# A second buffer slot for the outer layer-norm statistics in the pipelined layer-2 node phase

A Trainium2 kernel in raw Bass, reviewed for correctness before it was run.

## The reference

~~~python
import numpy as np
import jax
import jax.numpy as jnp
def _softmax(x, axis=-1):
    return jax.nn.softmax(x, axis=axis)
def _gelu(x):
    return jax.nn.gelu(x, approximate=True)
def _silu(x):
    return jax.nn.silu(x)
def _sigmoid(x):
    return jax.nn.sigmoid(x)
def _layernorm(x, axis=-1, eps=1e-05):
    m = jnp.mean(x, axis=axis, keepdims=True)
    v = jnp.var(x, axis=axis, keepdims=True)
    return (x - m) / jnp.sqrt(v + eps)
def _scatter_add(tgt, idx, src, axis=0):
    return tgt.at[idx].add(src)
def _segment_sum(src, seg, n):
    return jax.ops.segment_sum(src, seg, n)
kernel_name = 'mk_gnn_resnorm_d4_gnn_r8_462daf'
def setup_inputs(seed: int=0):
    np.random.seed(seed)
    _w = jnp.asarray
    def _rec_inputs():
        import jax
        import jax.numpy as jnp
        _gk = jax.random.key(seed)
        x = -0.000202 + 1 * jax.random.normal(jax.random.fold_in(_gk, 1), (6250, 128), jnp.float32)
        src = jax.random.randint(jax.random.fold_in(_gk, 2), (100000,), 0, 6250, jnp.int32)
        dst = jnp.minimum((6250 * jax.random.uniform(jax.random.fold_in(_gk, 3), (100000,)) ** 2.0).astype(jnp.int32), 49999)
        _o = jnp.argsort(dst, stable=True)
        src = src[_o]
        dst = dst[_o]
        edge_attr_64 = 0.000189758 + 1.00013 * jax.random.normal(jax.random.fold_in(_gk, 12), (100000, 64), jnp.float32)
        edge_weight = jax.random.uniform(jax.random.fold_in(_gk, 14), (100000,), jnp.float32, 0.0, 1)
        return (x, src, dst, edge_attr_64, edge_weight)
    x, src, dst, edge_attr_64, edge_weight = _rec_inputs()
    def _L0_gnn_setup():
        import jax, jax.numpy as jnp
        import numpy as np
        N_NODES = 6250
        key = jax.random.key(seed)
        k1, k2, k3, k4 = jax.random.split(key, 4)
        features = jax.random.normal(k1, (N_NODES, 128), dtype=jnp.float32)
        edge_weight = jax.random.uniform(k2, (100000,), dtype=jnp.float32)
        edge_src = jax.random.randint(k3, (100000,), 0, N_NODES, dtype=jnp.int64)
        edge_dst = jax.random.randint(k4, (100000,), 0, N_NODES, dtype=jnp.int64)
        return {'features': features, 'edge_weight': edge_weight, 'edge_src': edge_src, 'edge_dst': edge_dst}
    _L0_gnn_all = _L0_gnn_setup()
    _L0_gnn_in = {k: v for k, v in _L0_gnn_all.items() if k in ()}
    del _L0_gnn_all
    def _L1_gnn_setup():
        import jax, jax.numpy as jnp
        import numpy as np
        N, E, D = (6250, 100000, 128)
        H, C = (8, 16)
        NEG_SLOPE = 0.15
        def _layernorm(x, g, b, eps=1e-05):
            mu = jnp.mean(x, axis=-1, keepdims=True)
            var = jnp.mean(jnp.square(x - mu), axis=-1, keepdims=True)
            return (x - mu) * jax.lax.rsqrt(var + eps) * g + b
        key = jax.random.key(seed)
        ks = jax.random.split(key, 8)
        x = jax.random.normal(ks[0], (N, D), dtype=jnp.float32)
        edge_index = jax.random.randint(ks[1], (2, E), 0, N, dtype=jnp.int32)
        s = 1.0 / np.sqrt(D)
        return {'x': x, 'edge_index': edge_index, 'ln_g': jnp.ones((D,), jnp.float32), 'ln_b': jnp.zeros((D,), jnp.float32), 'W_l': jax.random.normal(ks[2], (D, H * C), jnp.float32) * s, 'b_l': jnp.zeros((H * C,), jnp.float32), 'W_r': jax.random.normal(ks[3], (D, H * C), jnp.float32) * s, 'b_r': jnp.zeros((H * C,), jnp.float32), 'att': jax.random.normal(ks[4], (H, C), jnp.float32) * (1.0 / np.sqrt(C)), 'bias': jnp.zeros((H * C,), jnp.float32)}
    _L1_gnn_all = _L1_gnn_setup()
    _L1_gnn_in = {k: v for k, v in _L1_gnn_all.items() if k in ('ln_g', 'ln_b', 'W_l', 'b_l', 'W_r', 'b_r', 'att', 'bias')}
    del _L1_gnn_all
    def _L2_gnn_setup():
        import jax, jax.numpy as jnp
        import numpy as np
        N_NODES = 6250
        N_EDGES = 100000
        HIDDEN = 128
        REL = 64
        def _layer_norm(x, gamma, beta, eps=1e-05):
            mu = jnp.mean(x, axis=-1, keepdims=True)
            var = jnp.mean(jnp.square(x - mu), axis=-1, keepdims=True)
            return (x - mu) * jax.lax.rsqrt(var + eps) * gamma + beta
        key = jax.random.key(seed)
        ks = jax.random.split(key, 12)
        s = lambda fan_in: 1.0 / np.sqrt(fan_in)
        inp = {'node_states': jax.random.normal(ks[0], (N_NODES, HIDDEN), dtype=jnp.float32), 'edge_index': jax.random.randint(ks[1], (2, N_EDGES), 0, N_NODES, dtype=jnp.int64), 'edge_rel_emb': jax.random.normal(ks[2], (N_EDGES, REL), dtype=jnp.float32), 'W1': jax.random.uniform(ks[3], (2 * HIDDEN + REL, HIDDEN), jnp.float32, -s(2 * HIDDEN + REL), s(2 * HIDDEN + REL)), 'b1': jax.random.uniform(ks[4], (HIDDEN,), jnp.float32, -s(2 * HIDDEN + REL), s(2 * HIDDEN + REL)), 'W2': jax.random.uniform(ks[5], (HIDDEN, HIDDEN), jnp.float32, -s(HIDDEN), s(HIDDEN)), 'b2': jax.random.uniform(ks[6], (HIDDEN,), jnp.float32, -s(HIDDEN), s(HIDDEN)), 'Wn': jax.random.uniform(ks[7], (HIDDEN, HIDDEN), jnp.float32, -s(HIDDEN), s(HIDDEN)), 'bn': jax.random.uniform(ks[8], (HIDDEN,), jnp.float32, -s(HIDDEN), s(HIDDEN)), 'gamma': jnp.ones((HIDDEN,), jnp.float32), 'beta': jnp.zeros((HIDDEN,), jnp.float32)}
        return inp
    _L2_gnn_all = _L2_gnn_setup()
    _L2_gnn_in = {k: v for k, v in _L2_gnn_all.items() if k in ('W1', 'b1', 'W2', 'b2', 'Wn', 'bn', 'gamma', 'beta')}
    del _L2_gnn_all
    def _L3_gnn_setup():
        import jax, jax.numpy as jnp
        import numpy as np
        N = 6250
        E = 100000
        D = 128
        OUT = 128
        def _elu5(x):
            return jnp.where(x > 0, x, 5.0 * jnp.expm1(x))
        key = jax.random.key(seed)
        ks = jax.random.split(key, 12)
        s = 1.0 / np.sqrt(D)
        return {'feat': jax.random.normal(ks[0], (N, D), dtype=jnp.float32), 'src': jax.random.randint(ks[1], (E,), 0, N, dtype=jnp.int32), 'dst': jax.random.randint(ks[2], (E,), 0, N, dtype=jnp.int32), 'w_self': jax.random.normal(ks[3], (D, OUT), dtype=jnp.float32) * s, 'b_self': jnp.zeros((OUT,), dtype=jnp.float32), 'w_neigh': jax.random.normal(ks[4], (D, OUT), dtype=jnp.float32) * s, 'b_neigh': jnp.zeros((OUT,), dtype=jnp.float32), 'w_id': jax.random.normal(ks[5], (D, OUT), dtype=jnp.float32) * s, 'b_id': jnp.zeros((OUT,), dtype=jnp.float32), 'a_low': jax.random.normal(ks[6], (OUT, 1), dtype=jnp.float32) * s, 'ab_low': jnp.zeros((1,), dtype=jnp.float32), 'a_high': jax.random.normal(ks[7], (OUT, 1), dtype=jnp.float32) * s, 'ab_high': jnp.zeros((1,), dtype=jnp.float32), 'a_id': jax.random.normal(ks[8], (OUT, 1), dtype=jnp.float32) * s, 'ab_id': jnp.zeros((1,), dtype=jnp.float32)}
    _L3_gnn_all = _L3_gnn_setup()
    _L3_gnn_in = {k: v for k, v in _L3_gnn_all.items() if k in ('w_self', 'b_self', 'w_neigh', 'b_neigh', 'w_id', 'b_id', 'a_low', 'ab_low', 'a_high', 'ab_high', 'a_id', 'ab_id')}
    del _L3_gnn_all
    return {'x': x, 'src': src, 'dst': dst, 'edge_attr_64': edge_attr_64, 'edge_weight': edge_weight, 'L1_gnn_ln_g': _L1_gnn_in['ln_g'], 'L1_gnn_ln_b': _L1_gnn_in['ln_b'], 'L1_gnn_W_l': _L1_gnn_in['W_l'], 'L1_gnn_b_l': _L1_gnn_in['b_l'], 'L1_gnn_W_r': _L1_gnn_in['W_r'], 'L1_gnn_b_r': _L1_gnn_in['b_r'], 'L1_gnn_att': _L1_gnn_in['att'], 'L1_gnn_bias': _L1_gnn_in['bias'], 'L2_gnn_W1': _L2_gnn_in['W1'], 'L2_gnn_b1': _L2_gnn_in['b1'], 'L2_gnn_W2': _L2_gnn_in['W2'], 'L2_gnn_b2': _L2_gnn_in['b2'], 'L2_gnn_Wn': _L2_gnn_in['Wn'], 'L2_gnn_bn': _L2_gnn_in['bn'], 'L2_gnn_gamma': _L2_gnn_in['gamma'], 'L2_gnn_beta': _L2_gnn_in['beta'], 'L3_gnn_w_self': _L3_gnn_in['w_self'], 'L3_gnn_b_self': _L3_gnn_in['b_self'], 'L3_gnn_w_neigh': _L3_gnn_in['w_neigh'], 'L3_gnn_b_neigh': _L3_gnn_in['b_neigh'], 'L3_gnn_w_id': _L3_gnn_in['w_id'], 'L3_gnn_b_id': _L3_gnn_in['b_id'], 'L3_gnn_a_low': _L3_gnn_in['a_low'], 'L3_gnn_ab_low': _L3_gnn_in['ab_low'], 'L3_gnn_a_high': _L3_gnn_in['a_high'], 'L3_gnn_ab_high': _L3_gnn_in['ab_high'], 'L3_gnn_a_id': _L3_gnn_in['a_id'], 'L3_gnn_ab_id': _L3_gnn_in['ab_id']}
def reference(x, src, dst, edge_attr_64, edge_weight, L1_gnn_ln_g, L1_gnn_ln_b, L1_gnn_W_l, L1_gnn_b_l, L1_gnn_W_r, L1_gnn_b_r, L1_gnn_att, L1_gnn_bias, L2_gnn_W1, L2_gnn_b1, L2_gnn_W2, L2_gnn_b2, L2_gnn_Wn, L2_gnn_bn, L2_gnn_gamma, L2_gnn_beta, L3_gnn_w_self, L3_gnn_b_self, L3_gnn_w_neigh, L3_gnn_b_neigh, L3_gnn_w_id, L3_gnn_b_id, L3_gnn_a_low, L3_gnn_ab_low, L3_gnn_a_high, L3_gnn_ab_high, L3_gnn_a_id, L3_gnn_ab_id):
    import jax
    import jax.numpy as jnp
    def _L0_gnn_ref(features, edge_weight, edge_src, edge_dst):
        import jax, jax.numpy as jnp
        import numpy as np
        N_NODES = 6250
        msgs = edge_weight[:, None] * features[edge_src]
        out = jax.ops.segment_sum(msgs, edge_dst, num_segments=N_NODES)
        return out
    def _L1_gnn_ref(x, edge_index, ln_g, ln_b, W_l, b_l, W_r, b_r, att, bias):
        import jax, jax.numpy as jnp
        import numpy as np
        N, E, D = (6250, 100000, 128)
        H, C = (8, 16)
        NEG_SLOPE = 0.15
        def _layernorm(x, g, b, eps=1e-05):
            mu = jnp.mean(x, axis=-1, keepdims=True)
            var = jnp.mean(jnp.square(x - mu), axis=-1, keepdims=True)
            return (x - mu) * jax.lax.rsqrt(var + eps) * g + b
        src, dst = (edge_index[0], edge_index[1])
        h = _layernorm(x, ln_g, ln_b)
        xl = (h @ W_l + b_l).reshape(N, H, C)
        xr = (h @ W_r + b_r).reshape(N, H, C)
        e = xl[src] + xr[dst]
        e_act = jnp.where(e > 0, e, NEG_SLOPE * e)
        alpha = jnp.einsum('ehc,hc->eh', e_act, att)
        m = jax.ops.segment_max(alpha, dst, num_segments=N)
        ex = jnp.exp(alpha - m[dst])
        denom = jax.ops.segment_sum(ex, dst, num_segments=N)
        a = ex / (denom[dst] + 1e-16)
        msg = xl[src] * a[:, :, None]
        out = jax.ops.segment_sum(msg, dst, num_segments=N)
        out = out.reshape(N, H * C) + bias
        h2 = jax.nn.relu(out)
        return x + h2
    def _L2_gnn_ref(node_states, edge_index, edge_rel_emb, W1, b1, W2, b2, Wn, bn, gamma, beta):
        import jax, jax.numpy as jnp
        import numpy as np
        N_NODES = 6250
        N_EDGES = 100000
        HIDDEN = 128
        REL = 64
        def _layer_norm(x, gamma, beta, eps=1e-05):
            mu = jnp.mean(x, axis=-1, keepdims=True)
            var = jnp.mean(jnp.square(x - mu), axis=-1, keepdims=True)
            return (x - mu) * jax.lax.rsqrt(var + eps) * gamma + beta
        src, dst = (edge_index[0], edge_index[1])
        m_input = jnp.concatenate([node_states[src], node_states[dst], edge_rel_emb], axis=-1)
        h = jax.nn.relu(m_input @ W1 + b1)
        messages = jax.nn.relu(h @ W2 + b2)
        agg = jax.ops.segment_sum(messages, dst, num_segments=node_states.shape[0])
        updated = node_states + jax.nn.relu(agg @ Wn + bn)
        return _layer_norm(updated, gamma, beta)
    def _L3_gnn_ref(feat, src, dst, w_self, b_self, w_neigh, b_neigh, w_id, b_id, a_low, ab_low, a_high, ab_high, a_id, ab_id):
        import jax, jax.numpy as jnp
        import numpy as np
        N = 6250
        E = 100000
        D = 128
        OUT = 128
        def _elu5(x):
            return jnp.where(x > 0, x, 5.0 * jnp.expm1(x))
        n = feat.shape[0]
        deg = jax.ops.segment_sum(jnp.ones((src.shape[0],), feat.dtype), dst, num_segments=n)
        nsum = jax.ops.segment_sum(feat[src], dst, num_segments=n)
        h_neigh = jnp.where(deg[:, None] > 0, nsum / jnp.maximum(deg, 1.0)[:, None], 0.0)
        fs = feat @ w_self + b_self
        fn = h_neigh @ w_neigh + b_neigh
        low = jax.nn.relu(fs + fn)
        high = jax.nn.relu(fs - fn)
        identity = jax.nn.relu(feat @ w_id + b_id)
        def _att(x, a, b):
            xd = jax.lax.stop_gradient(x)
            norm = jnp.linalg.norm(xd, axis=1, keepdims=True) + 1e-16
            return jax.nn.sigmoid(_elu5(xd / norm @ a + b))
        att_low = _att(low, a_low, ab_low)
        att_high = _att(high, a_high, ab_high)
        att_mlp = _att(identity, a_id, ab_id)
        return 3.0 * (att_low * low + att_high * high + att_mlp * identity)
    edge_index = jnp.stack([src, dst])
    x = _layernorm(x + _L0_gnn_ref(x, edge_weight, src, dst), axis=-1)
    x = _layernorm(x + _L1_gnn_ref(x, edge_index, L1_gnn_ln_g, L1_gnn_ln_b, L1_gnn_W_l, L1_gnn_b_l, L1_gnn_W_r, L1_gnn_b_r, L1_gnn_att, L1_gnn_bias), axis=-1)
    x = _layernorm(x + _L2_gnn_ref(x, edge_index, edge_attr_64, L2_gnn_W1, L2_gnn_b1, L2_gnn_W2, L2_gnn_b2, L2_gnn_Wn, L2_gnn_bn, L2_gnn_gamma, L2_gnn_beta), axis=-1)
    x = _layernorm(x + _L3_gnn_ref(x, src, dst, L3_gnn_w_self, L3_gnn_b_self, L3_gnn_w_neigh, L3_gnn_b_neigh, L3_gnn_w_id, L3_gnn_b_id, L3_gnn_a_low, L3_gnn_ab_low, L3_gnn_a_high, L3_gnn_ab_high, L3_gnn_a_id, L3_gnn_ab_id), axis=-1)
    return x
_drawn_inputs = setup_inputs
def setup_inputs(seed=0):
    import zlib
    import numpy as np
    out = dict(_drawn_inputs(seed))
    spreads = {'L1_gnn_ln_g': (1.0, 0.2),
     'L1_gnn_ln_b': (0.0, 0.1),
     'L1_gnn_b_l': (0.0, 0.1),
     'L1_gnn_b_r': (0.0, 0.8),
     'L1_gnn_bias': (0.0, 0.1),
     'L2_gnn_gamma': (1.0, 0.2),
     'L2_gnn_beta': (0.0, 0.1),
     'L3_gnn_b_self': (0.0, 0.1),
     'L3_gnn_b_neigh': (0.0, 0.1),
     'L3_gnn_b_id': (0.0, 0.1)}
    factors = {'L2_gnn_b1': 2.682, 'L2_gnn_bn': 2.781}
    for name, (base, spread) in spreads.items():
        noise = np.random.default_rng([zlib.crc32(name.encode()), seed]).standard_normal(out[name].shape)
        drawn = base * np.exp(spread * noise) if base else spread * noise
        out[name] = jnp.asarray(drawn.astype(out[name].dtype))
    for name, factor in factors.items():
        out[name] = (out[name] * factor).astype(out[name].dtype)
    return out
~~~

## The kernel before

This version failed with a data race:

~~~text
RaceCondition: Single-core race (core 0)
WRITE(rstd) without proper synchronization with prior op READ(rstd) which is Activation instruction #2567, but this WRITE is only synchronized with Activation instructions through #2566.
Prior Instruction I-47290 : ACT Activation wait:S[state_stored]>=16 out=[dt.float32@nodes_set+896:[[3584, 128], [1, 128]]] in=[dt.float32@nodes_set+1792:[[3584, 128], [1, 128]], dt.float32@nshift_set+7:[[14, 128], [1, 1]], dt.float32@rstd_set+7:[[14, 128], [1, 1]], 0] func=ActivationFunctionType.Identity 
Current Instruction I-57912 : DVE Reciprocal wait:S[std_ready]>=19 out=[dt.float32@rstd_set+7:[[14, 128], [1, 7]]] in=[dt.float32@std_set+7:[[14, 128], [1, 7]]]  update:S[outer_step]++1
~~~

Parts that the change does not touch are left out, as marked.

~~~python
from contextlib import ExitStack
import concourse.bass as bass
from concourse import mybir
F32 = mybir.dt.float32
I32 = mybir.dt.int32
U32 = mybir.dt.uint32
U8 = mybir.dt.uint8
BF16 = mybir.dt.bfloat16
ALU = mybir.AluOpType
ACT = mybir.ActivationFunctionType
AX_X = mybir.AxisListType.X
NODES, EDGES, D, REL, HEADS = 6250, 100000, 128, 64, 8
P = 128
HC = D // HEADS
TQ = 4
NIT = 14
QB = 14
NQ = NIT * QB
NT = NQ * TQ
EPAD = NT * P
CH = 7
TP = NT // CH
NB = -(-NODES // P)
NPAD = NB * P
BT = 7
NBAT = NB // BT
QE = TQ * P
UNDER_WAY = 42
WRING = 7
RING = 2 * WRING
FILLS = WRING
ONEHOT_RING = {0: 7, 1: 2, 2: 2, 3: 7}
PARTIAL_BANKS = {0: (4, 5, 6, 0), 2: (4, 6), 3: (4, 6, 5, 2)}
IOTA_BANK = 7
ROWW = D + 2 * HEADS
ROW_BYTES = 4 * D
ZROW, ZROWS = NT, 7 * P
PROWS = ZROWS + EPAD
XROWS = NPAD + P
BIG = 1.0e38
SLOPE = 0.15
EPS = 1e-5
LRANK, SLOT, WEIGHT, FIRST = range(4)
HI, LO = range(2)
HIST_LEAD, COUNT_LEAD = 10, 8
ACCW = NPAD + QE
SUMS_RING = 6
ONEHOT_LEAD = 5
GATHER_QUADS = 4
PE_QUADS, DVE_QUADS, SP_QUADS = 4, 7, 4
FULL_TILES = -(-EDGES // P)
LAST_TILES = FULL_TILES - (NQ - 1) * TQ
NO_RANK = 255.0
assert NT * P >= EDGES and 0 < LAST_TILES <= TQ and NB % BT == 0 and NT % CH == 0 and QB % RING == 0 and ZROW < ZROWS
def gnn_program(nc, x, src_e, dst_t, prev_t, next_t, dst_e, last_row, weight_e, rel_t,
# ... lines 56 to 59 left out
    with ExitStack() as ctx:
        def sb(name, shape, dt=F32):
            return ctx.enter_context(nc.sbuf_tensor(name, shape, dt))
        def sem(name):
            return ctx.enter_context(nc.semaphore(name))
        def dram(name, shape, dt=F32):
            return nc.dram_tensor(name, shape, dt, kind="Internal").ap()
# ... lines 67 to 133 left out
        acc = sb("acc", [P, ACCW])
        lrow_i, lrow = acc[0:TP, 0:NT].bitcast(I32), acc[0:TP, NT:2 * NT]
        penc = acc[0:HEADS, 2 * NT:4 * NT].rearrange("p (k t) -> p k t", k=2)
        agg = acc[:, 4 * NT:4 * NT + BT * ROWW].rearrange("p (b f) -> p b f", f=ROWW)
        sums_ring = [acc[:, k:k + BT * ROWW].rearrange("p (b f) -> p b f", f=ROWW)
                     for base in (4 * NT, 0) for k in range(base, base + 3 * BT * ROWW, BT * ROWW)]
        part_s = acc[:, 4 * NT + BT * ROWW:4 * NT + (BT + 2 * TQ) * ROWW].rearrange("p (r t f) -> p r t f", r=2, f=ROWW)
        cmax = work[0:HEADS, 0:3 * NT].rearrange("p (k t) -> p k t", k=3)
        cexp = sb("cexp", [TP, 4, CH, HEADS])
        nodes = sb("nodes", [P, 4 * BT, D])
        y7, x7, h7, ht7 = (nodes[:, k * BT:(k + 1) * BT, :] for k in range(4))
        nt7 = sb("nt7", [P, BT, D])
        out7 = sb("out7", [P, BT, 2 * D])
        tails = agg[0:TP]
        heads = out7[0:TP].rearrange("p b f -> p (b f)")[:, 0:CH * ROWW].rearrange("p (c f) -> p c f", f=ROWW)
        own = work[:, 0:NB * D].rearrange("p (j f) -> p j f", f=D)
        mix = work[:, NB * D:NB * D + BT * 2 * D].rearrange("p (b f) -> p b f", f=2 * D)
        mix_a = work[:, NB * D + BT * 2 * D:NB * D + 2 * BT * 2 * D].rearrange("p (b f) -> p b f", f=2 * D)
        mix_sq = out7
        more = {0: nodes, 1: nodes, 2: nodes,
                3: work[:, NB * D:NB * D + WRING * QE].rearrange("p (r f) -> p r f", f=D)}
        def quad_rows(l, q):
            s = q % RING
            of, s = (g, s) if s < WRING else (more[l], s - WRING)
            return of[:, s * TQ:(s + 1) * TQ, :]
        bst = sb("bst", [P, BT, 6])
        mv = sb("mv", [P, 2, BT, 2])
        var, std, rstd, nshift = (sb(n, [P, 2, BT]) for n in ("var", "std", "rstd", "nshift"))
        nwt2 = sb("nwt2", [P, 2, BT])
        nwt = nwt2[:, 0]
        rden = sb("rden", [P, BT, HEADS])
        z_id, z_mix = sb("z_id", [P, 5, BT]), sb("z_mix", [P, 5, BT * 2])
        hist = sb("hist", [NB, 8, P])
        histi = sb("histi", [NB, 2, P], I32)
        nlr_s = sb("nlr_s", [NB, P], BF16)
        htot = sb("htot", [NB, 2])
        def tview(k, dt=F32):
            v = work[0:TP, k * CH * P:(k + 1) * CH * P]
            return (v if dt == F32 else v.bitcast(dt)).rearrange("p (c e) -> p c e", e=P)
        dti, dpi, dni = tview(0, I32), tview(1, I32), tview(2, I32)
        dtf, dpf, dnf = tview(3), tview(4), tview(5)
        chg, loc, lastf = tview(6), tview(7), tview(8)
        lrank, slotf, sloti = tview(9), tview(10), tview(11, I32)
        zeros = sb("zeros", [P, ROWW])
        def nview(buf, parts=P, dt=F32):
            v = buf[0:parts].rearrange("p b f -> p (b f)")
            return v if dt == F32 else v.bitcast(dt)
        dst_ei, wcol = acc[:, 0:NT].bitcast(I32), acc[:, NT:2 * NT]
        hilo_i = acc[:, 2 * NT:4 * NT].bitcast(I32).rearrange("p (k t) -> p k t", k=2)
        lrank_b = nview(nt7, TP, BF16)[:, 0:CH * P].rearrange("p (c e) -> p c e", e=P)
        tsm = sb("tsm", [TP, 12, CH])
        rank0_s = sb("rank0_s", [TP, CH], I32)
        tail0_i = sb("tail0_i", [TP, 2, CH], I32)
        xr0_i = sb("xr0_i", [NB, P], I32)
        sums_h = (h7, ht7)
        both_sums = None
        bank = []
        while len(bank) < 8:
            if len(bank) == 4:
                both_sums = ctx.enter_context(nc.psum_tensor("bank4_5", [P, 2, 512], F32))
                bank += [both_sums[:, 0, :], both_sums[:, 1, :]]
            else:
                bank.append(ctx.enter_context(nc.psum_tensor(f"bank{len(bank)}", [P, 512], F32)))
# ... lines 197 to 227 left out
        node_rows, node_rows_read = [sem(f"node_rows{s}") for s in range(SUMS_RING)], sem("node_rows_read")
        var_ready, std_ready = sem("var_ready"), sem("std_ready")
        norm_ready, xt_done, xt_copied, z_done, node_out = (
            sem(n) for n in ("norm_ready", "xt_done", "xt_copied", "z_done", "node_out"))
# ... lines 232 to 235 left out
        state_kept, state_stored = sem("state_kept"), sem("state_stored")
        scale_ready, centred, applied, split_ready = (sem(n) for n in ("scale_ready", "centred", "applied", "split_ready"))
        mix_copied, square_ready, mix_read, exp_wanted, exp_ready = (
            sem(n) for n in ("mix_copied", "square_ready", "mix_read", "exp_wanted", "exp_ready"))
        inner_stats, outer_stats, residual_step, inner_step, outer_step = (
            sem(n) for n in ("inner_stats", "outer_stats", "residual_step", "inner_step", "outer_step"))
        out_ready, out_stored = sem("out_ready"), sem("out_stored")
        def uses(n, q, ring):
# ... lines 244 to 254 left out
        STEP_WEIGHTS, STEP_TABLES = 2, 20
# ... lines 256 to 261 left out
        def tiles_of(i):
            return LAST_TILES if i == NQ - 1 else TQ
        def quad_gathered(l, i):
            tiles = TQ * ((NQ // RING) * l + i // RING + 1)
# ... lines 266 to 292 left out
        N_WEIGHTS = 31
# ... lines 294 to 406 left out
        def _(pool):
# ... lines 408 to 483 left out
            def select(layer, b):
# ... lines 485 to 487 left out
                if layer == 2:
                    if b == 0:
                        pool.wait_ge(partial_done, FILLS + 3 * NQ)
                    pool.tensor_scalar(sel[:, at % 2].rearrange("p r n -> p (r n)"), nlr[:, at % 2, :], iota_col[:, 0:1],
                                       None, ALU.is_equal).then_inc(sel_ready, 1)
                else:
                    if b == 0:
                        pool.wait_ge(partial_done, FILLS + 4 * NQ)
# ... lines 496 to 524 left out
        OWN_BANKS = (0, 1)
        OWN_ROWS = (range(0, 4), range(4, BT))
        @block.tensor
        def _(pe):
# ... lines 529 to 564 left out
            def sum_ranks(l, rows_of, rows_ready):
                held = []
                def stage(n, q):
# ... lines 568 to 580 left out
                    for t in range(TQ):
                        if t == TQ - 1 and l == 3 and i + 1 < NQ:
                            pe.wait_ge(gathered[(i + 1) % RING], quad_gathered(l, i + 1))
                        last = mm(to[:, bass.ds(off[t], P) if t else slice(0, P)], rows_of(l, q, t), onehot[:, r, t, :], start=t == 0, stop=t == TQ - 1)
                    last.then_inc(partial_done, 1)
                return stage
# ... lines 587 to 655 left out
            def project_pairs(b, banks, w, bias):
                for k in range(4):
# ... lines 658 to 660 left out
                    if b % NBAT == NBAT - 1:
                        f0, wide = D * (1 - k // 2), D
                        blocks = range(4 * (k % 2), min(4 * (k % 2) + 4, BT))
                    else:
                        f0, wide = 0, 2 * D
                        blocks = range(2 * k, min(2 * k + 2, BT))
                    for m, r in enumerate(blocks):
                        at = to[:, m * wide:(m + 1) * wide]
                        last = mm(at, ht7[:, r, :], w[:, f0:f0 + wide], stop=bias is None)
                        if bias is not None:
                            last = mm(at, ones_b[:], bias[:, f0:f0 + wide], start=False)
                    last.then_inc(pair_done if k < 3 else z_done, 1)
            flip_windows(0)
            select_sums(0, 4)
# ... lines 675 to 764 left out
            def own_projections(b, q):
                if q == STEP_FLIP:
                    pe.wait_ge(norm_ready, 2 * NBAT + b + 1)
                    pe.wait_ge(xt_copied, 2 * NBAT + b + 1)
                    pe.wait_ge(split_ready, b + 1)
                    to_columns(x7, D, 0).then_inc(xt_done, 1)
                for half, at in enumerate((STEP_PROJECT, STEP_PROJECT2)):
                    if q == at:
                        if half == 0:
                            pe.wait_ge(xt_copied, 2 * NBAT + b + 2)
                        else:
                            pe.wait_ge(half_split, b + 1)
                        for r in OWN_ROWS[half]:
# ... lines 778 to 804 left out
        def _(act):
# ... lines 806 to 810 left out
            act.sem_inc(split_ready, 1)
            for s in (xt_copied, node_out, applied):
                act.sem_inc(s, 1)
            act.sem_inc(sums_done, 1)
# ... lines 815 to 844 left out
            def load_columns(l):
                def stage(n, q):
# ... lines 847 to 849 left out
                    if l == 1:
                        if i >= WRING:
                            store_landed(i - WRING)
                        act.dma_start(pen[:, s, :, :].rearrange("p k e -> p (k e)"),
                                      pen_d[bass.ds(i * TQ * HEADS, TQ * HEADS), :]).then_inc(loaded[l][s], 16)
                    else:
                        act.dma_start(rel[0:REL, s, :], rel_t[:, bass.ds(i * QE, QE)]).then_inc(loaded[l][s], 16)
                return stage
            def root(count, k=0):
                act.wait_ge(var_ready, count + 1)
                nc.scalar.activation(std[:, k], var[:, k], ACT.Sqrt).then_inc(std_ready, 1)
            def columns_out(done, base=0):
                act.wait_ge(xt_done, done + 2)
# ... lines 863 to 865 left out
            def rows_out(b, banks, to_d):
# ... lines 867 to 870 left out
                for k in range(4):
                    if k < 3:
                        act.wait_ge(pair_done, 3 * b + k + 1)
                    else:
                        act.wait_ge(z_done, b + 2)
                    if last_batch:
                        f0, r0, w, c = D * (1 - k // 2), 4 * (k % 2), D, 4 - k % 2
                    else:
                        f0, r0, w, c = 0, 2 * k, 2 * D, 2 if k < 3 else 1
                    nc.scalar.copy(to[:, r0:r0 + c, f0:f0 + w],
                                   bank[banks[k % len(banks)]][:, 0:c * w].rearrange("p (r f) -> p r f", f=w)
                                   ).then_inc(pair_read, 1)
                    if k == (1 if last_batch else 3):
                        act.wait_ge(pair_read, 4 * b + k + 1)
                        act.sem_inc(node_out, 1)
                act.wait_ge(pair_read, 4 * b + 4)
                act.dma_start(to_d[at:at + BT * P, :].rearrange("(j k) f -> k j f", k=P),
                              to[:, :, 0:D]).then_inc(rows_stored[b % 2], 16)
            def copy_rows(at):
                act.wait_ge(flips_done, at + 1)
                if at >= 2:
                    act.wait_ge(sums_done, at)
                nc.scalar.copy(rows[:, at % 2, 0:4, :], bank[0][:, :].rearrange("p (r f) -> p r f", f=D))
                nc.scalar.copy(rows[:, at % 2, 4:BT, :],
                               bank[1][:, 0:3 * D].rearrange("p (r f) -> p r f", f=D)).then_inc(rows_copied, 1)
            def apply_norm(of, to, k, count, done, free=None):
                act.wait_ge(scale_ready, count + 1)
                if free is not None:
                    act.wait_ge(free[0], free[1])
                for r in range(BT):
                    last = nc.scalar.activation(to[:, r, :], of[:, r, :], ACT.Identity, bias=nshift[:, k, r:r + 1],
                                                scale=rstd[:, k, r:r + 1])
                last.then_inc(done, 1)
            act.wait_ge(prep_dve, 3)
            clear_first(0)
            sweep([(clear_again(0), 0)])
            act.wait_ge(hist_dve, 3)
            act.wait_ge(zeroed, 16 * 3)
            def first_std(b):
                act.wait_ge(var_ready, b + 1)
                nc.scalar.activation(std[:], var[:], ACT.Sqrt).then_inc(std_ready, 1)
            def first_norm(b):
                apply_norm((y7, x7)[b % 2], h7, 1, b, norm_ready, (xt_done, b + 1))
            nc.scalar.activation(std[:, 0], ones[:, 0:BT], ACT.Sqrt)
            copy_rows(0)
            copy_rows(1)
            first_std(0)
            first_norm(0)
            copy_rows(2)
            for b in range(NBAT):
                if b == 0:
                    columns_out(b, 2).then_inc(xt_copied, 1)
                if b + 1 < NBAT:
                    first_std(b + 1)
                if b >= 1:
                    columns_out(b, 2).then_inc(xt_copied, 1)
                if b + 1 < NBAT:
                    first_norm(b + 1)
                if b + 3 < NBAT:
                    copy_rows(b + 3)
                rows_out(b, (6, 7), xl_d)
            def slopes(n, q):
                i, r = n * QB + q, q % 2
                act.wait_ge(expanded[1], i + 1 + WRING)
                nc.scalar.mul(slope[:, r, :], bank[r][:, :], SLOPE).then_inc(slope_ready, 1)
            def copy_scores(n, q):
                i, r = n * QB + q, q % 2
# ... lines 938 to 941 left out
                act.wait_ge(max_t_done, i + 3)
                weights = bank[2][:, 0:TQ * HEADS]
                nc.scalar.activation(weights, weights, ACT.Exp).then_inc(ex_ready, 1)
            sweep([(slopes, 4), (copy_scores, 3), (put_partials, 0),
                   (load_columns(1), WRING + 1), (exponentials, 2)])
            act.wait_ge(chain_dve, 2)
            nc.scalar.activation(cexp[:, 0], cexp[:, 0], ACT.Exp)
            nc.scalar.activation(cexp[:, 1], cexp[:, 1], ACT.Exp)
            nc.scalar.activation(cexp[:, 2], cexp[:, 2], ACT.Exp).then_inc(chain_act, 1)
            root(NBAT)
            columns_out(NBAT).then_inc(xt_copied, 1)
            for b in range(NBAT, 2 * NBAT):
                rows_out(b, (2, 3, 4, 5), a_d)
                if b + 1 < 2 * NBAT:
                    root(b + 1)
                    columns_out(b + 1).then_inc(xt_copied, 1)
            def hidden(n, q):
                i, r = n * QB + q, q % 2
                act.wait_ge(expanded[2], i + 1 + WRING)
                nc.scalar.activation(hid[:, r, :], bank[r][:, :], ACT.Relu, bias=b1c[:, 0:1]).then_inc(hidden_ready, 1)
            act.wait_ge(rel_cleared, 1)
            clear_first(2)
            sweep([(load_columns(2), WRING + 1), (hidden, 2), (clear_again(2), 0)])
            def inner_norm(b):
                apply_norm(y7, nt7, 0, NBAT + (0 if b == 0 else 2 * b - 1), centred)
            def new_states(b):
                apply_norm(sums_h[b % 2], x7, 1, NBAT + (2 * NBAT - 1 if b == NBAT - 1 else 2 * b + 2), applied,
                           (state_stored, 16 + 16 * b))
                act.wait_ge(applied, b + 2)
                act.dma_start(x3_d[b * BT * P:(b + 1) * BT * P, :].rearrange("(j k) f -> k j f", k=P),
                              x7[:]).then_inc(state_stored, 16)
                nc.scalar.copy(states(b), x7[:]).then_inc(state_kept, 1)
            copy_rows(NBAT)
            copy_rows(NBAT + 1)
            root(2 * NBAT)
            inner_norm(0)
            for b in range(1, NBAT):
                root(2 * NBAT + 2 * b - 1)
                if b + 1 < NBAT:
                    copy_rows(NBAT + b + 1)
                inner_norm(b)
                root(2 * NBAT + 2 * b, 1)
                if b >= 2:
                    new_states(b - 2)
            root(2 * NBAT + 2 * NBAT - 1, 1)
            new_states(NBAT - 2)
            new_states(NBAT - 1)
            def gate(z, k, count):
                act.wait_ge(exp_wanted, count + 1)
                if k == 0:
                    nc.scalar.activation(z[:, 2, :], z[:, 1, :], ACT.Sqrt).then_inc(exp_ready, 1)
                else:
                    nc.scalar.activation(z[:, 2, :], z[:, 1, :], ACT.Exp, scale=(1.0, -1.0)[k - 1]).then_inc(exp_ready, 1)
            def split(b, k, c):
                z = bank[OWN_BANKS[k % 2]][:, 0:c * 2 * D].rearrange("p (r f) -> p r f", f=2 * D)
                nc.scalar.copy(own[:, bass.ds(b * BT + 2 * k, c), :], z[:, :, 0:D])
                return nc.scalar.activation(y7[:, 2 * k:2 * k + c, :], z[:, :, D:], ACT.Relu)
            def own_columns(b, q):
                if q == STEP_COLUMNS:
                    columns_out(2 * NBAT + b).then_inc(xt_copied, 1)
                if q == STEP_SPLIT:
                    act.wait_ge(half_done, b + 1)
                    act.wait_ge(mix_read, b + 1)
                    for k in range(2):
                        last = split(b, k, 2)
                    last.then_inc(half_split, 1)
                if q == STEP_SPLIT2:
                    act.wait_ge(z_done, 2 * NBAT + b + 2)
                    for k in range(2, 4):
                        split(b, k, 2 if k < 3 else 1)
                    act.drain()
                    nc.scalar.activation(h7[:], y7[:], ACT.Square).then_inc(split_ready, 1)
# ... lines 1014 to 1018 left out
            def copy_rows_2(b):
                act.wait_ge(flips_done, 2 * NBAT + b + 1)
                act.wait_ge(sums_done, 2 * NBAT + b + 1)
                for k in range(4):
                    c = 2 if k < 3 else 1
                    last = nc.scalar.copy(rows_2[:, 2 * k:2 * k + c, :],
                                          bank[k][:, 0:c * 2 * D].rearrange("p (r f) -> p r f", f=2 * D))
                last.then_inc(rows_copied, 1)
            def mix_rows(b):
                act.wait_ge(sums_done, 2 * NBAT + b + 2)
                act.wait_ge(mix_read, NBAT + b + 1)
                for k in range(4):
                    c = 2 if k < 3 else 1
                    last = nc.scalar.activation(mix[:, 2 * k:2 * k + c, :],
                                                bank[4 + k][:, 0:c * 2 * D].rearrange("p (r f) -> p r f", f=2 * D), ACT.Relu)
# ... lines 1034 to 1040 left out
            def results(b):
                apply_norm(y7, x7, 0, 3 * NBAT + b, out_ready, (out_stored, 16 + 16 * b))
                act.wait_ge(out_ready, b + 1)
                act.dma_start(out[b * BT * P:(b + 1) * BT * P, :].rearrange("(j k) f -> k j f", k=P),
                              x7[:]).then_inc(out_stored, 16)
            def mix_step(b):
                mix_rows(b)
# ... lines 1048 to 1050 left out
                if not first:
                    root(4 * NBAT + b - 1)
                squares(b)
                gates(b)
# ... lines 1055 to 1057 left out
            for b in range(NBAT):
                mix_step(b)
            root(4 * NBAT + NBAT - 1)
            results(NBAT - 1)
        @block.vector
        def _(dve):
# ... lines 1064 to 1202 left out
            def norm_stats(of, k=0):
# ... lines 1204 to 1206 left out
                for r in range(BT):
                    v.bn_aggr(mv[:, k, r, :], bst[:, r, :])
                dve.drain()
                v.tensor_scalar(var[:, k], mv[:, k, :, 1], EPS, None, ALU.add).then_inc(var_ready, 1)
            def norm_scale(count, k=0):
                r1 = rstd[:, k]
                dve.wait_ge(std_ready, count + 1)
                v.reciprocal(r1, std[:, k])
                dve.drain()
                v.scalar_tensor_tensor(out=nwt, in0=r1, scalar=-0.5, in1=r1, op0=ALU.mult, op1=ALU.mult)
                dve.drain()
                v.tensor_tensor(nwt, nwt, var[:, k], ALU.mult)
                dve.drain()
                v.scalar_tensor_tensor(out=r1, in0=nwt, scalar=1.5, in1=r1, op0=ALU.add, op1=ALU.mult)
                dve.drain()
            def norm_shift(count, k=0):
                norm_scale(count, k)
                v.scalar_tensor_tensor(out=nshift[:, k], in0=mv[:, k, :, 0], scalar=-1.0, in1=rstd[:, k],
                                       op0=ALU.mult, op1=ALU.mult)
                dve.drain()
                dve.sem_inc(scale_ready, 1)
            def layer_norm(to, of, count):
                norm_stats(of)
                norm_scale(count)
                for r in range(BT):
                    v.tensor_scalar(to[:, r, :], of[:, r, :], mv[:, 0, r, 0:1], rstd[:, 0, r:r + 1], ALU.subtract, ALU.mult)
                dve.drain()
            def bc7(v2):
                return v2.unsqueeze(1).broadcast_to([P, BT, D])
            def tables(m, q):
# ... lines 1237 to 1288 left out
                if q == STEP_TABLES + 2:
# ... lines 1290 to 1312 left out
                    v.tensor_tensor(hist[:, 6, :], hist[:, 6, :], hist[:, 1, :], ALU.mult)
                    v.reciprocal(hist[:, 7, :], hist[:, 7, :])
                    dve.drain()
                    v.tensor_tensor(hist[:, 5, :], hist[:, 5, :], hist[:, 1, :], ALU.mult)
# ... lines 1317 to 1345 left out
            first_windows(0)
            select(0)
            select(1)
            for b in range(NBAT):
                y = (y7, x7)[b % 2]
                dve.wait_ge(sums_done, b + 2)
                if b >= 2:
                    dve.wait_ge(norm_ready, b - 1)
                for k in range(2):
                    c = (4, 3)[k]
                    last = v.tensor_tensor(y[:, 4 * k:4 * k + c, :],
                                           bank[4 + k][:, 0:c * D].rearrange("p (r f) -> p r f", f=D),
                                           xa[:, b * BT + 4 * k:b * BT + 4 * k + c, :], ALU.add)
                last.then_inc(sums_read, 1)
                dve.drain()
                for r in range(BT):
                    v.bn_stats(bst[:, r, :], y[:, r, :])
                dve.drain()
                for r in range(BT):
                    v.bn_aggr(mv[:, 0, r, :], bst[:, r, :])
                dve.drain()
                v.tensor_scalar(var[:, 0], mv[:, 0, :, 1], EPS, None, ALU.add)
                v.tensor_scalar(var[:, 1], mv[:, 0, :, 1], 1.0 + EPS, EPS * EPS, ALU.mult, ALU.add).then_inc(var_ready, 1)
                dve.wait_ge(std_ready, b + 1)
                if b >= 1:
                    dve.wait_ge(norm_ready, b)
                v.reciprocal(rstd[:], std[:])
                dve.drain()
                v.scalar_tensor_tensor(out=nwt2[:], in0=rstd[:], scalar=-0.5, in1=rstd[:], op0=ALU.mult, op1=ALU.mult)
                dve.drain()
                v.tensor_tensor(nwt2[:], nwt2[:], var[:], ALU.mult)
                dve.drain()
                v.scalar_tensor_tensor(out=rstd[:], in0=nwt2[:], scalar=1.5, in1=rstd[:], op0=ALU.add, op1=ALU.mult)
                dve.drain()
                v.scalar_tensor_tensor(out=nshift[:, 1], in0=mv[:, 0, :, 0], scalar=-1.0, in1=rstd[:, 1],
                                       op0=ALU.mult, op1=ALU.mult)
                dve.drain()
                dve.sem_inc(scale_ready, 1)
                if b + 2 < NBAT:
                    select(b + 2)
                for r in range(BT):
                    v.tensor_scalar(xa[:, b * BT + r, :], y[:, r, :], mv[:, 0, r, 0:1], rstd[:, 0, r:r + 1],
                                    ALU.subtract, ALU.mult)
                dve.drain()
            dve.sem_inc(first_states_kept, 1)
            dve.wait_ge(pair_read, 4 * NBAT)
            v.tensor_copy(iota_ps, iota_row[:])
            dve.wait_ge(lrow_in, 16)
            dve.wait_ge(rows_saved, 16 * (2 + 2 * CH))
            v.tensor_copy(lrow, lrow_i)
            v.memset(rec[:, :, WEIGHT], 1.0)
            v.memset(penc, -BIG)
            dve.drain()
            v.tensor_tensor(penc[:, 0, 1:], lrow[0:HEADS, 1:], lrow[0:HEADS, 0:NT - 1], ALU.not_equal)
            v.tensor_tensor(penc[:, 1, 0:NT - 1], lrow[0:HEADS, 1:], lrow[0:HEADS, 0:NT - 1], ALU.not_equal)
            for c2 in range(CH):
                for c in range(c2 + 1):
                    v.tensor_scalar(chain_m[:, c2 * (c2 + 1) // 2 + c, :], lrow[:, c2 * TP:(c2 + 1) * TP],
                                    dlast[:, c:c + 1], None, ALU.is_equal)
# ... lines 1405 to 1476 left out
            for b in range(NBAT):
# ... lines 1478 to 1480 left out
                dve.drain()
                v.reciprocal(rden[:], rden[:])
                dve.drain()
                v.tensor_tensor(y7[:].rearrange("p b (h c) -> p b h c", c=HC),
# ... lines 1485 to 1511 left out
            sweep([(messages, 1), (transposed_one_hots(2, TQ + 2), 3), (accumulate(2, 2), 0), (equal_slots(2, 2), 2)])
            def inverse_of_std(k, count, step):
                dve.wait_ge(std_ready, count + 1)
                v.reciprocal(rstd[:, k], std[:, k]).then_inc(step, 1)
            def minus_half_square(k, step, done):
                dve.wait_ge(step, done + 1)
                v.scalar_tensor_tensor(out=nwt2[:, k], in0=rstd[:, k], scalar=-0.5, in1=rstd[:, k],
                                       op0=ALU.mult, op1=ALU.mult).then_inc(step, 1)
            def times_variance(k, step, done):
                dve.wait_ge(step, done + 2)
                v.tensor_tensor(nwt2[:, k], nwt2[:, k], var[:, k], ALU.mult).then_inc(step, 1)
            def inverse_once_more(k, step, done):
                dve.wait_ge(step, done + 3)
                v.scalar_tensor_tensor(out=rstd[:, k], in0=nwt2[:, k], scalar=1.5, in1=rstd[:, k],
                                       op0=ALU.add, op1=ALU.mult).then_inc(step, 1)
            def mean_shift(k, step, done):
                dve.wait_ge(step, done + 4)
                v.scalar_tensor_tensor(out=nshift[:, k], in0=mv[:, k, :, 0], scalar=-1.0, in1=rstd[:, k],
                                       op0=ALU.mult, op1=ALU.mult).then_inc(scale_ready, 1)
            def variance(k, step, done):
                dve.wait_ge(step, done + 1)
                for r in range(BT):
                    last = v.bn_aggr(mv[:, k, r, :], bst[:, r, :])
                last.then_inc(step, 1)
                dve.wait_ge(step, done + 2)
                v.tensor_scalar(var[:, k], mv[:, k, :, 1], EPS, None, ALU.add).then_inc(var_ready, 1)
            def updated(b):
                dve.wait_ge(sums_done, NBAT + b + 2)
# ... lines 1540 to 1554 left out
            def scaled(b):
                dve.wait_ge(centred, b + 1)
                if b >= 2:
                    dve.wait_ge(applied, b)
                v.tensor_tensor(sums_h[b % 2], nt7[:], bc7(gamma_b[:]), ALU.mult).then_inc(residual_step, 1)
            def shifted(b):
                h = sums_h[b % 2]
                dve.wait_ge(residual_step, 3 * b + 1)
                v.tensor_tensor(h, h, bc7(beta_b[:]), ALU.add).then_inc(residual_step, 1)
            def residual(b):
                h = sums_h[b % 2]
                dve.wait_ge(residual_step, 3 * b + 2)
                v.tensor_tensor(h, h, states(b), ALU.add).then_inc(residual_step, 1)
            def outer_rows(b, first, end):
                for r in range(first, end):
                    if r == 0:
                        dve.wait_ge(residual_step, 3 * b + 3)
                    last = v.bn_stats(bst[:, r, :], sums_h[b % 2][:, r, :])
                    if r == BT - 1:
                        last.then_inc(outer_stats, 1)
            first_windows(1)
            for b in range(NBAT + 2):
                inner, before, outer = b < NBAT, 0 <= b - 1 < NBAT, 0 <= b - 2
                done_i, done_o = 4 * b, 4 * (b - 2)
                count_i = 2 * NBAT + (0 if b == 0 else 2 * b - 1)
                count_o = 2 * NBAT + (2 * NBAT - 1 if b - 2 == NBAT - 1 else 2 * (b - 2) + 2)
                if inner:
                    updated(b)
                if outer:
                    inverse_of_std(1, count_o, outer_step)
                if inner:
                    inner_rows(b, 0, 2)
                if outer:
                    minus_half_square(1, outer_step, done_o)
                if inner:
                    inner_rows(b, 2, 5)
                if outer:
                    times_variance(1, outer_step, done_o)
                if inner:
                    inner_rows(b, 5, BT)
                if outer:
                    inverse_once_more(1, outer_step, done_o)
                if before:
                    scaled(b - 1)
                if outer:
                    mean_shift(1, outer_step, done_o)
                if inner:
                    variance(0, inner_stats, 2 * b)
                if before:
                    shifted(b - 1)
                    residual(b - 1)
                if inner:
                    inverse_of_std(0, count_i, inner_step)
                if before:
                    outer_rows(b - 1, 0, 2)
                if inner:
                    minus_half_square(0, inner_step, done_i)
                if before:
                    outer_rows(b - 1, 2, 4)
                if inner:
                    times_variance(0, inner_step, done_i)
                if before:
                    outer_rows(b - 1, 4, 6)
                if inner:
                    inverse_once_more(0, inner_step, done_i)
                if before:
                    outer_rows(b - 1, 6, BT)
                if inner:
                    mean_shift(0, inner_step, done_i)
                if before:
                    variance(1, outer_stats, 2 * (b - 1))
            def squared_norm(z):
                v.tensor_scalar(z[:, 1, :], z[:, 1, :], 1e-34, None, ALU.max)
                dve.drain()
                dve.sem_inc(exp_wanted, 1)
            def score(z, k, count):
                ab = ab_b[:, 2:3] if k == 1 else ab_b[:, 0:2]
                dve.wait_ge(exp_ready, count + 1)
                v.reciprocal(z[:, 3, :], z[:, 2, :])
                dve.drain()
                v.tensor_tensor(z[:, 3, :], z[:, 3, :], z[:, 1, :], ALU.mult)
                dve.drain()
                v.tensor_tensor(z[:, 3, :], z[:, 3, :], z[:, 2, :], ALU.add)
                dve.drain()
                v.tensor_scalar(z[:, 3, :], z[:, 3, :], 0.5, 1e-16, ALU.mult, ALU.add)
                dve.drain()
                v.reciprocal(z[:, 3, :], z[:, 3, :])
                dve.drain()
                v.tensor_tensor(z[:, 0, :], z[:, 0, :], z[:, 3, :], ALU.mult)
                dve.drain()
                v.tensor_tensor(z[:, 0, :].rearrange("p (b k) -> p b k", k=k), z[:, 0, :].rearrange("p (b k) -> p b k", k=k),
                                ab.unsqueeze(1).broadcast_to([P, BT, k]), ALU.add)
                dve.drain()
                v.tensor_scalar(z[:, 1, :], z[:, 0, :], 0.0, None, ALU.min)
                v.tensor_scalar(z[:, 4, :], z[:, 0, :], 0.0, -5.0, ALU.max, ALU.add)
                dve.drain()
                dve.sem_inc(exp_wanted, 1)
# ... lines 1652 to 1657 left out
            def sigmoid(z, count):
                dve.wait_ge(exp_ready, count + 3)
                v.tensor_scalar(z[:, 3, :], z[:, 2, :], 1.0, None, ALU.add)
                dve.drain()
                v.reciprocal(z[:, 3, :], z[:, 3, :])
                dve.drain()
                v.tensor_scalar(z[:, 3, :], z[:, 3, :], 3.0, None, ALU.mult)
                dve.drain()
            def own_gate(b, q):
                if q == STEP_STATES:
                    dve.wait_ge(xt_done, 2 * NBAT + b + 1)
                    v.tensor_copy(x7[:], states(b)).then_inc(norm_ready, 1)
                if q == STEP_DOTS:
                    dve.wait_ge(split_ready, b + 2)
# ... lines 1672 to 1724 left out
def kernel(**inputs):
# ... lines 1726 to 1753 left out
    args = {n: nc.dram_tensor(f"in_{n}", a.shape, mybir.dt.from_np(a.dtype), kind="ExternalInput").ap()
            for n, a in arrays.items()}
    res = nc.dram_tensor("out_x", (NPAD, D), F32, kind="ExternalOutput").ap()
# ... lines 1757 to 1760 left out
~~~

## The change

The node phase of layer 2 runs two layer norms per batch in a software pipeline, and the statistics of the outer norm for one batch are produced while ScalarE may still be applying those of the batch before. The change gives `mv`, `var`, `std`, `rstd`, `nshift` and `nwt2` a third slot. Slot 0 stays with the inner norm, and the outer norm of batch j uses slot `1 + j % 2`. The layer-0 code that worked on whole two-slot tensors is narrowed to `[:, 0:2]`.

~~~diff
--- before.py
+++ after.py
@@ -156,11 +156,11 @@
             s = q % RING
             of, s = (g, s) if s < WRING else (more[l], s - WRING)
             return of[:, s * TQ:(s + 1) * TQ, :]
         bst = sb("bst", [P, BT, 6])
-        mv = sb("mv", [P, 2, BT, 2])
-        var, std, rstd, nshift = (sb(n, [P, 2, BT]) for n in ("var", "std", "rstd", "nshift"))
-        nwt2 = sb("nwt2", [P, 2, BT])
+        mv = sb("mv", [P, 3, BT, 2])
+        var, std, rstd, nshift = (sb(n, [P, 3, BT]) for n in ("var", "std", "rstd", "nshift"))
+        nwt2 = sb("nwt2", [P, 3, BT])
         nwt = nwt2[:, 0]
         rden = sb("rden", [P, BT, HEADS])
         z_id, z_mix = sb("z_id", [P, 5, BT]), sb("z_mix", [P, 5, BT * 2])
         hist = sb("hist", [NB, 8, P])
@@ -907,9 +907,9 @@
             act.wait_ge(hist_dve, 3)
             act.wait_ge(zeroed, 16 * 3)
             def first_std(b):
                 act.wait_ge(var_ready, b + 1)
-                nc.scalar.activation(std[:], var[:], ACT.Sqrt).then_inc(std_ready, 1)
+                nc.scalar.activation(std[:, 0:2], var[:, 0:2], ACT.Sqrt).then_inc(std_ready, 1)
             def first_norm(b):
                 apply_norm((y7, x7)[b % 2], h7, 1, b, norm_ready, (xt_done, b + 1))
             nc.scalar.activation(std[:, 0], ones[:, 0:BT], ACT.Sqrt)
             copy_rows(0)
@@ -964,9 +964,9 @@
             sweep([(load_columns(2), WRING + 1), (hidden, 2), (clear_again(2), 0)])
             def inner_norm(b):
                 apply_norm(y7, nt7, 0, NBAT + (0 if b == 0 else 2 * b - 1), centred)
             def new_states(b):
-                apply_norm(sums_h[b % 2], x7, 1, NBAT + (2 * NBAT - 1 if b == NBAT - 1 else 2 * b + 2), applied,
+                apply_norm(sums_h[b % 2], x7, 1 + b % 2, NBAT + (2 * NBAT - 1 if b == NBAT - 1 else 2 * b + 2), applied,
                            (state_stored, 16 + 16 * b))
                 act.wait_ge(applied, b + 2)
                 act.dma_start(x3_d[b * BT * P:(b + 1) * BT * P, :].rearrange("(j k) f -> k j f", k=P),
                               x7[:]).then_inc(state_stored, 16)
@@ -979,12 +979,12 @@
                 root(2 * NBAT + 2 * b - 1)
                 if b + 1 < NBAT:
                     copy_rows(NBAT + b + 1)
                 inner_norm(b)
-                root(2 * NBAT + 2 * b, 1)
+                root(2 * NBAT + 2 * b, 1 + (b - 1) % 2)
                 if b >= 2:
                     new_states(b - 2)
-            root(2 * NBAT + 2 * NBAT - 1, 1)
+            root(2 * NBAT + 2 * NBAT - 1, 1 + (NBAT - 1) % 2)
             new_states(NBAT - 2)
             new_states(NBAT - 1)
             def gate(z, k, count):
                 act.wait_ge(exp_wanted, count + 1)
@@ -1368,15 +1368,15 @@
                 v.tensor_scalar(var[:, 1], mv[:, 0, :, 1], 1.0 + EPS, EPS * EPS, ALU.mult, ALU.add).then_inc(var_ready, 1)
                 dve.wait_ge(std_ready, b + 1)
                 if b >= 1:
                     dve.wait_ge(norm_ready, b)
-                v.reciprocal(rstd[:], std[:])
-                dve.drain()
-                v.scalar_tensor_tensor(out=nwt2[:], in0=rstd[:], scalar=-0.5, in1=rstd[:], op0=ALU.mult, op1=ALU.mult)
-                dve.drain()
-                v.tensor_tensor(nwt2[:], nwt2[:], var[:], ALU.mult)
-                dve.drain()
-                v.scalar_tensor_tensor(out=rstd[:], in0=nwt2[:], scalar=1.5, in1=rstd[:], op0=ALU.add, op1=ALU.mult)
+                v.reciprocal(rstd[:, 0:2], std[:, 0:2])
+                dve.drain()
+                v.scalar_tensor_tensor(out=nwt2[:, 0:2], in0=rstd[:, 0:2], scalar=-0.5, in1=rstd[:, 0:2], op0=ALU.mult, op1=ALU.mult)
+                dve.drain()
+                v.tensor_tensor(nwt2[:, 0:2], nwt2[:, 0:2], var[:, 0:2], ALU.mult)
+                dve.drain()
+                v.scalar_tensor_tensor(out=rstd[:, 0:2], in0=nwt2[:, 0:2], scalar=1.5, in1=rstd[:, 0:2], op0=ALU.add, op1=ALU.mult)
                 dve.drain()
                 v.scalar_tensor_tensor(out=nshift[:, 1], in0=mv[:, 0, :, 0], scalar=-1.0, in1=rstd[:, 1],
                                        op0=ALU.mult, op1=ALU.mult)
                 dve.drain()
@@ -1580,25 +1580,25 @@
                 count_o = 2 * NBAT + (2 * NBAT - 1 if b - 2 == NBAT - 1 else 2 * (b - 2) + 2)
                 if inner:
                     updated(b)
                 if outer:
-                    inverse_of_std(1, count_o, outer_step)
+                    inverse_of_std(1 + b % 2, count_o, outer_step)
                 if inner:
                     inner_rows(b, 0, 2)
                 if outer:
-                    minus_half_square(1, outer_step, done_o)
+                    minus_half_square(1 + b % 2, outer_step, done_o)
                 if inner:
                     inner_rows(b, 2, 5)
                 if outer:
-                    times_variance(1, outer_step, done_o)
+                    times_variance(1 + b % 2, outer_step, done_o)
                 if inner:
                     inner_rows(b, 5, BT)
                 if outer:
-                    inverse_once_more(1, outer_step, done_o)
+                    inverse_once_more(1 + b % 2, outer_step, done_o)
                 if before:
                     scaled(b - 1)
                 if outer:
-                    mean_shift(1, outer_step, done_o)
+                    mean_shift(1 + b % 2, outer_step, done_o)
                 if inner:
                     variance(0, inner_stats, 2 * b)
                 if before:
                     shifted(b - 1)
@@ -1621,9 +1621,9 @@
                     outer_rows(b - 1, 6, BT)
                 if inner:
                     mean_shift(0, inner_step, done_i)
                 if before:
-                    variance(1, outer_stats, 2 * (b - 1))
+                    variance(1 + (b - 1) % 2, outer_stats, 2 * (b - 1))
             def squared_norm(z):
                 v.tensor_scalar(z[:, 1, :], z[:, 1, :], 1e-34, None, ALU.max)
                 dve.drain()
                 dve.sem_inc(exp_wanted, 1)
~~~

## The check

The check is the build for the chip, then a run in the instruction-level simulator with its race detector on. The run must end, and the outputs must be finite and agree with the reference within bounds. The ways it can end:

A. it passes
B. a data race: two accesses to the same memory (SBUF, PSUM or DRAM) that nothing orders, a PSUM bank conflict among them
C. a semaphore race: a wait that different increments can meet, or an increment or clear that is not ordered with a wait and can change what the wait sees
D. deadlock or hang: instructions wait on each other for ever, whether the build finds the cycle, the simulator stops, or the run times out
E. NaN or inf turns up in an output or on the way
F. wrong values: finite, but they differ from the reference by more than the check allows
G. a read of memory that was never written or still holds another tile's data, or an access out of bounds
H. the build refuses the kernel: no space, an operand or instruction that the hardware rules do not allow, or a check of the builder such as low-precision accumulation
I. the chip stops the program with an error

## The review, before the run

NB = 49, BT = 7 and NBAT = 7, so the DVE loop runs trips b = 0..8. Trip b finishes the outer norm of batch b-2.

**The reported race.** ScalarE reads `rstd` slot 1 in `new_states(0)`. DVE wrote that slot again in trip 3, where `std_ready>=19` gives count_o = 18, which is batch 1. Trip 3 now writes slot 1 + 3%2 = 2, which nobody has used before.

**Reuse at distance two.** Trip b writes the `rstd` slot last read by `new_states(b-4)`.
- `applied` starts at 1 from `act.sem_inc(s, 1)`, so it equals j+2 once the activations of `new_states(j)` have finished.
- Trip b-1 runs `scaled(b-2)`, whose `dve.wait_ge(applied, b)` becomes applied >= b-2. That means the activations of `new_states(b-4)` are complete.
- Trip 4: `scaled(2)` in trip 3 waits applied >= 2, which is `new_states(0)`.
- Trip 7: `scaled(5)` waits for 5, which is `new_states(3)`.
- Trip 8: `scaled(6)` waits for 6, which is `new_states(4)`.
- Every reuse is covered, and `nshift` is written later in the trip than `rstd`.

**Slot agreement for batch j.**
- `variance(1 + (b-1) % 2, ...)` runs in trip j+1 and uses 1+j%2.
- `root(2 * NBAT + 2 * b, 1 + (b - 1) % 2)` runs at ScalarE iteration j+1 and uses the same slot. The last root uses 1+(NBAT-1)%2 = 1 for batch 6.
- The five outer steps run in trip j+2 with 1+b%2 = 1+j%2, and `new_states(b)` uses `1 + b % 2`.
- All agree, and slot 2 is written before each read.

**`var` and `std`.**
- `variance` for batch j overwrites `var` after DVE has waited in trip j for the std of batch j-2, so ScalarE's read is over.
- `times_variance` of batch j-2 is ordered by the `outer_step` wait in `inverse_once_more`.
- `root` for batch j waits for `var_ready` from trip j+1, after `inverse_of_std` of batch j-2.

**Counts, unchanged by the edit.**
- `var_ready`: trip 0 gives 2·NBAT, trip b gives 2·NBAT+2b-1 and 2·NBAT+2b, and trip 7 gives 2·NBAT+13. The roots use the same order.
- `scale_ready`: batch 0 outer is NBAT+2, inner 2 is NBAT+3, and batch 6 outer is NBAT+13. The last matches the special case in `new_states`.
- `outer_step` advances by four per batch, matching `done_o = 4 * (b - 2)`.
- No wait was added, so no new cycle appears. `scaled(b-1)` needs only `new_states(b-3)` and `inner_norm(b-1)`, which ScalarE reaches before it needs trip b.

**Other shared buffers in the loop.**
- `sums_h[b % 2]` is guarded by the same `applied` wait.
- `bst` is used by DVE alone, and each `variance` waits for its own aggregation before the next rows are written.
- Slot 0 of `rstd` is rewritten only after `scaled(b-1)` has waited for `centred`.
- `x7` is guarded by `state_stored`, and the ScalarE copy from it follows `act.wait_ge(applied, b + 2)`.

**Shapes and uninitialised reads.** In layer 0, `first_std`, the reciprocal and the Newton steps are all cut to `0:2`. Layers 1 and 3 take `[:, 0]` by default. No visible whole-tensor use of the enlarged tensors remains, so slot 2 is not read as NaN. The arithmetic is the same.

**Space.** `mv` grows by 56 bytes per partition and the five others by 28 each, 196 bytes in all. The kernel aliases `acc`, `work` and `nodes` heavily, so SBUF may be close to full. The allocation list is only partly visible.

**Least trusted place.** The hand-over into layer 3 was not reached by the failing run. `own_gate` writes `x7` after `dve.wait_ge(xt_done, 2 * NBAT + b + 1)`, which for b = 0 looks met early. The last x3 store and the ScalarE copy out of `x7` must be ordered by a `state_stored` or `state_kept` wait in lines not shown. The existence of `state_kept` suggests such a wait is there. The change does not touch it.

A 0.69, B 0.14, C 0.02, D 0.02, E 0.01, F 0.04, G 0.02, H 0.05, I 0.01

Forecast: A

## The result

The version failed with a data race.

~~~text
RaceCondition: Single-core race (core 0)
WRITE(nodes) without proper synchronization with prior op READ(nodes) which is Activation instruction #2653, but this WRITE is only synchronized with Activation instructions through #2651.
Prior Instruction I-47407 : ACT TensorCopy out=[dt.float32@xa_set+3584:[[6272, 128], [1, 896]]] in=[dt.float32@nodes_set+896:[[3584, 128], [1, 896]]]  update:S[state_kept]++1
Current Instruction I-47412 : ACT Activation wait:S[state_stored]>=96 out=[dt.float32@nodes_set+896:[[3584, 128], [1, 128]]] in=[dt.float32@nodes_set+2688:[[3584, 128], [1, 128]], dt.float32@nshift_set+14:[[21, 128], [1, 1]], dt.float32@rstd_set+14:[[21, 128], [1, 1]], 0] func=ActivationFunctionType.Identity 
~~~

## The repair

A later version passed the same check. Against the failing version:

~~~diff
--- before.py
+++ after.py
@@ -959,18 +959,20 @@
                 i, r = n * QB + q, q % 2
                 act.wait_ge(expanded[2], i + 1 + WRING)
                 nc.scalar.activation(hid[:, r, :], bank[r][:, :], ACT.Relu, bias=b1c[:, 0:1]).then_inc(hidden_ready, 1)
             act.wait_ge(rel_cleared, 1)
             clear_first(2)
             sweep([(load_columns(2), WRING + 1), (hidden, 2), (clear_again(2), 0)])
             def inner_norm(b):
                 apply_norm(y7, nt7, 0, NBAT + (0 if b == 0 else 2 * b - 1), centred)
             def new_states(b):
+                if b >= 1:
+                    act.wait_ge(state_kept, b)
                 apply_norm(sums_h[b % 2], x7, 1 + b % 2, NBAT + (2 * NBAT - 1 if b == NBAT - 1 else 2 * b + 2), applied,
                            (state_stored, 16 + 16 * b))
                 act.wait_ge(applied, b + 2)
                 act.dma_start(x3_d[b * BT * P:(b + 1) * BT * P, :].rearrange("(j k) f -> k j f", k=P),
                               x7[:]).then_inc(state_stored, 16)
                 nc.scalar.copy(states(b), x7[:]).then_inc(state_kept, 1)
             copy_rows(NBAT)
             copy_rows(NBAT + 1)
             root(2 * NBAT)
~~~

## Why

**The fault.** `new_states(b)` on ScalarE reuses one tile, `x7`, every batch. Seven Identity activations write it, the last one incrementing `applied`. A DMA and a copy then read it: `x7[:]).then_inc(state_stored, 16)` and `nc.scalar.copy(states(b), x7[:]).then_inc(state_kept, 1)`. Before the next batch overwrites `x7`, the only guard tied to either reader is `(state_stored, 16 + 16 * b)`. That covers the DMA. Nothing in `new_states` waits for the copy to finish reading; it increments `state_kept`, and no line of this function waits on that.

**Reading the message.** Offset 896 in `nodes` is BT·D = 7·128, so it is `x7`. The current write waits `S[state_stored]>=96`; 16 + 16b = 96 gives b = 5. Its `rstd_set+14` is slot 2 = 1 + 5 % 2. The prior copy writes `xa_set+3584`, and 3584 / 896 = 4, so it belongs to batch 4. The race is the copy in `new_states(4)` against the first write of `new_states(5)`.

**Why not earlier.** Earlier batches are ordered by accident, through VectorE.
- For j = 0..3, `new_states(j)` runs in ScalarE loop trip j+2, and trip j+3 follows it.
- That trip issues `root(2 * NBAT + 2 * b - 1)` after the copy. VectorE waits for its `std_ready`, runs the inner norm and increments `scale_ready`, and `inner_norm(b)` waits for that.
- So before `new_states(j+1)`, ScalarE has waited on something that follows the copy.
- `new_states(4)` runs in the last trip, b = 6. Only `root(2 * NBAT + 2 * NBAT - 1, ...)` stands between it and `new_states(5)`.
- `new_states(5)` waits for `scale_ready` >= NBAT + 12 + 1 = 20. VectorE gives that in trip 7, after `std_ready` >= 27, which comes from `root(26)`, issued before `new_states(4)`.
- In the same trip `scaled(6)` waits for `applied` >= 6, the last activation of batch 4. That too precedes the copy.

If the DMA issue counts as an ACT instruction, the last activation, DMA and copy would be #2651, #2652 and #2653. That fits "through #2651", though the numbering is not shown.

By the same count the pair 5 to 6 is open as well. `new_states(6)` needs `scale_ready` >= 21, which rests on `root(27)`, issued before `new_states(5)`. The tool stopped earlier, so this is not run.

**Relation to the change.** The edit did not create this. The same lines stood in the version before, whose run stopped at the `rstd` race. The third slot removed that race: the run no longer stopped at an `rstd` rewrite and got as far as batch 5.

**The repair.** `if b >= 1: act.wait_ge(state_kept, b)` makes `new_states(b)` wait for the copies of batches 0 to b-1. For b = 5 it needs five increments, the fifth being batch 4's copy; for b = 6 it covers the other open pair. For b = 1..4 it restates an order that already held. It is a cure: the increment sits on the copy itself. The waited increments come earlier on the same engine, so it adds no cycle. The repair has no other lines, and the later version passed.

**Not settled.** The definition of `states` is left out; its layout is inferred from the offsets.

## On a chip

Harm is unlikely, but no rule shown excludes it. By rough estimate from the Trainium skill's pages "ScalarE: Activation LUTs" and "DMA: Bandwidth & Descriptors", the copy of 896 elements takes about 0.93 µs, while the DMA issued just before it, whose completion the write does await, carries a cost of about 2 µs plus the transfer. That is a timing margin and not an order, and nothing shown measures this same-engine write after read on ScalarE.

## The review in hindsight

The step that went wrong is "`x7` is guarded by `state_stored`, and the ScalarE copy from it follows `act.wait_ge(applied, b + 2)`." That checks that the copy comes after the writes. It does not check that the next batch's writes come after the copy's read. `x7` has two readers, and `state_stored` speaks for the DMA alone. The review named no wait for the end of the copy's read, although the code around it waits on `applied` even between two ScalarE steps.

Writing down both readers of `x7` would have shown that the copy's own semaphore, `state_kept`, is not waited on in `new_states`. The two calls placed back to back after the loop, `new_states(NBAT - 2)` and `new_states(NBAT - 1)`, were the places to try, since no `inner_norm` stands between either of them and the `new_states` call before it.

The review came close under "Least trusted place". It named the copy out of `x7` and `state_kept`, but looked only at the hand-over into layer 3, and settled it with "The existence of `state_kept` suggests such a wait is there." Its account of the new slots, counts and the reuse at distance two holds, and the run reached past the old race.

## What to carry to other kernels

When a buffer is reused, list every reader and find the wait or explicit drain that covers each one; a wait on the DMA that reads it says nothing about a copy issued after that DMA that reads it too, even on the engine that will write next. In a software pipeline, check the drain trips separately, because the steady trips may be ordered only through work that the last calls no longer have between them. After a fix for one reported race, trace the rest of the phase that the earlier run never reached.
